# Layernorm, exterior-product causal attention and complex tensor-train feed-forward with residual

A Trainium2 kernel in raw Bass for eight cores, and a series of changes to it. Each change is traced through the code, then its result is given.

Each of eight cores handles four sequences of 2048 tokens, in chunks of four 128-token tiles. TE computes q/k projections, values and output rows in the PSUM bank F through generators (`qk_unit`, `v_unit`, `out_unit`, `bias_unit`) that `pull` advances one unit at a time between attention steps. An attention step writes score tiles of four heads into the four banks of S, SE takes their exponential into one of three `ex` buffers, VE masks diagonal tiles, and TE sums into OA, OB and DN. VE does layernorm and exterior products apart from their inverse roots, which SE takes, and evicts F, OA and OB, GE builds the feed-forward weights and adds the bias rows to the residual, and SY issues loads, stores and DMA transposes. Every cross-engine order is an explicit semaphore count, kept by the class `Sem` and by tables such as `s_free`, `ex_free`, `f_free` and `kv_used`.

## The reference

~~~python
import numpy as np
import jax
import jax.numpy as jnp
def _softmax(x, axis=-1):
    return jax.nn.softmax(x, axis=axis)
def _gelu(x):
    return jax.nn.gelu(x, approximate=True)
def _silu(x):
    return jax.nn.silu(x)
def _sigmoid(x):
    return jax.nn.sigmoid(x)
def _layernorm(x, axis=-1, eps=1e-5):
    m = jnp.mean(x, axis=axis, keepdims=True)
    v = jnp.var(x, axis=axis, keepdims=True)
    return (x - m) / jnp.sqrt(v + eps)
def _scatter_add(tgt, idx, src, axis=0):
    return tgt.at[idx].add(src)
def _segment_sum(src, seg, n):
    return jax.ops.segment_sum(src, seg, n)
kernel_name = 'mk_prb_d1_jaxref_1024_7d342d'
def setup_inputs(seed: int = 0):
    np.random.seed(seed)
    _w = jnp.asarray
    def _L0_attn_setup():
        import jax, jax.numpy as jnp
        import numpy as np
        _PAIRS = [(0, 1), (0, 2), (0, 3), (1, 2), (1, 3), (2, 3)]
        _J6 = jnp.array([[0, 0, 0, 0, 0, 1], [0, 0, 0, 0, -1, 0], [0, 0, 0, 1, 0, 0], [0, 0, 1, 0, 0, 0], [0, -1, 0, 0, 0, 0], [1, 0, 0, 0, 0, 0]], dtype=jnp.float32)
        _SCALE = 6.0 ** (-0.5)
        def exterior(p1, p2):
            parts = [p1[..., i] * p2[..., j] - p1[..., j] * p2[..., i] for i, j in _PAIRS]
            L = jnp.stack(parts, axis=-1)
            n = jnp.maximum(jnp.linalg.norm(L, axis=-1, keepdims=True), 1e-12)
            return L / n
        key = jax.random.key(seed)
        ks = jax.random.split(key, 9)
        B, T, D, H = (2, 2048, 1024, 16)
        s = D ** (-0.5)
        return {'x': jax.random.normal(ks[0], (B, T, D), dtype=jnp.float32), 'W1_q': jax.random.normal(ks[1], (4 * H, D), dtype=jnp.float32) * s, 'W2_q': jax.random.normal(ks[2], (4 * H, D), dtype=jnp.float32) * s, 'W1_k': jax.random.normal(ks[3], (4 * H, D), dtype=jnp.float32) * s, 'W2_k': jax.random.normal(ks[4], (4 * H, D), dtype=jnp.float32) * s, 'W_v': jax.random.normal(ks[5], (D, D), dtype=jnp.float32) * s, 'b_v': jnp.zeros((D,), dtype=jnp.float32), 'W_out': jax.random.normal(ks[6], (D, D), dtype=jnp.float32) * s, 'b_out': jnp.zeros((D,), dtype=jnp.float32)}
    _L0_attn_in = _L0_attn_setup()
    def _L0_ffn_setup():
        import jax, jax.numpy as jnp
        import numpy as np
        OUT_FEATURES = 512
        IN_FEATURES = 512
        def _unfold_tt(G1, G2):
            W = jnp.einsum('abcd,cefg->abefdg', G1, G2)
            return W.reshape(OUT_FEATURES, IN_FEATURES)
        key = jax.random.key(seed)
        ks = jax.random.split(key, 5)
        std = np.sqrt(2.0 / IN_FEATURES).astype(np.float32)
        x = jax.random.normal(ks[0], (8, 4096, 2 * IN_FEATURES), dtype=jnp.float32)
        G1_R = jax.random.uniform(ks[1], (1, 32, 4, 32), jnp.float32, -std, std)
        G2_R = jax.random.uniform(ks[2], (4, 16, 1, 16), jnp.float32, -std, std)
        G1_I = jax.random.uniform(ks[3], (1, 32, 4, 32), jnp.float32, -std, std)
        G2_I = jax.random.uniform(ks[4], (4, 16, 1, 16), jnp.float32, -std, std)
        bias_real = jnp.zeros((OUT_FEATURES,), jnp.float32)
        bias_imag = jnp.zeros((OUT_FEATURES,), jnp.float32)
        return {'x': x, 'G1_R': G1_R, 'G2_R': G2_R, 'G1_I': G1_I, 'G2_I': G2_I, 'bias_real': bias_real, 'bias_imag': bias_imag}
    _L0_ffn_in = _L0_ffn_setup()
    _d = {
        "L0_attn_x": _L0_attn_in["x"],
        "L0_attn_W1_q": _L0_attn_in["W1_q"],
        "L0_attn_W2_q": _L0_attn_in["W2_q"],
        "L0_attn_W1_k": _L0_attn_in["W1_k"],
        "L0_attn_W2_k": _L0_attn_in["W2_k"],
        "L0_attn_W_v": _L0_attn_in["W_v"],
        "L0_attn_b_v": _L0_attn_in["b_v"],
        "L0_attn_W_out": _L0_attn_in["W_out"],
        "L0_attn_b_out": _L0_attn_in["b_out"],
        "L0_ffn_G1_R": _L0_ffn_in["G1_R"],
        "L0_ffn_G2_R": _L0_ffn_in["G2_R"],
        "L0_ffn_G1_I": _L0_ffn_in["G1_I"],
        "L0_ffn_G2_I": _L0_ffn_in["G2_I"],
        "L0_ffn_bias_real": _L0_ffn_in["bias_real"],
        "L0_ffn_bias_imag": _L0_ffn_in["bias_imag"],
    }
    _x0 = _d["L0_attn_x"]
    _d["L0_attn_x"] = jax.random.normal(jax.random.fold_in(jax.random.key(seed), 1), (32, 2048, 1024), dtype=_x0.dtype)
    del _x0
    return _d
def reference(L0_attn_x, L0_attn_W1_q, L0_attn_W2_q, L0_attn_W1_k, L0_attn_W2_k, L0_attn_W_v, L0_attn_b_v, L0_attn_W_out, L0_attn_b_out, L0_ffn_G1_R, L0_ffn_G2_R, L0_ffn_G1_I, L0_ffn_G2_I, L0_ffn_bias_real, L0_ffn_bias_imag):
    def _L0_attn_ref(x, W1_q, W2_q, W1_k, W2_k, W_v, b_v, W_out, b_out):
        import jax, jax.numpy as jnp
        import numpy as np
        _PAIRS = [(0, 1), (0, 2), (0, 3), (1, 2), (1, 3), (2, 3)]
        _J6 = jnp.array([[0, 0, 0, 0, 0, 1], [0, 0, 0, 0, -1, 0], [0, 0, 0, 1, 0, 0], [0, 0, 1, 0, 0, 0], [0, -1, 0, 0, 0, 0], [1, 0, 0, 0, 0, 0]], dtype=jnp.float32)
        _SCALE = 6.0 ** (-0.5)
        def exterior(p1, p2):
            parts = [p1[..., i] * p2[..., j] - p1[..., j] * p2[..., i] for i, j in _PAIRS]
            L = jnp.stack(parts, axis=-1)
            n = jnp.maximum(jnp.linalg.norm(L, axis=-1, keepdims=True), 1e-12)
            return L / n
        B, T, D = x.shape
        H = W1_q.shape[0] // 4
        d_head = D // H
        q1 = (x @ W1_q.T).reshape(B, T, H, 4)
        q2 = (x @ W2_q.T).reshape(B, T, H, 4)
        L_q = exterior(q1, q2)
        k1 = (x @ W1_k.T).reshape(B, T, H, 4)
        k2 = (x @ W2_k.T).reshape(B, T, H, 4)
        L_k = exterior(k1, k2)
        JL_k = L_k @ _J6.T
        scores = jnp.einsum('bqhc,bkhc->bhqk', L_q, JL_k) * _SCALE
        causal = jnp.tril(jnp.ones((T, T), dtype=bool))
        scores = jnp.where(causal, scores, -jnp.inf)
        attn = jax.nn.softmax(scores, axis=-1)
        v = (x @ W_v.T + b_v).reshape(B, T, H, d_head)
        out = jnp.einsum('bhqk,bkhd->bqhd', attn, v).reshape(B, T, D)
        return out @ W_out.T + b_out
    def _L0_ffn_ref(x, G1_R, G2_R, G1_I, G2_I, bias_real, bias_imag):
        import jax, jax.numpy as jnp
        import numpy as np
        OUT_FEATURES = 512
        IN_FEATURES = 512
        def _unfold_tt(G1, G2):
            W = jnp.einsum('abcd,cefg->abefdg', G1, G2)
            return W.reshape(OUT_FEATURES, IN_FEATURES)
        W_real = _unfold_tt(G1_R, G2_R)
        W_imag = _unfold_tt(G1_I, G2_I)
        x_real, x_imag = jnp.split(x, 2, axis=-1)
        out_real = x_real @ W_real.T - x_imag @ W_imag.T + bias_real
        out_imag = x_real @ W_imag.T + x_imag @ W_real.T + bias_imag
        return jnp.concatenate([out_real, out_imag], axis=-1)
    x = L0_attn_x
    xn = _layernorm(x, axis=-1)
    x = x + _L0_attn_ref(xn, L0_attn_W1_q, L0_attn_W2_q, L0_attn_W1_k, L0_attn_W2_k, L0_attn_W_v, L0_attn_b_v, L0_attn_W_out, L0_attn_b_out) + _L0_ffn_ref(xn, L0_ffn_G1_R, L0_ffn_G2_R, L0_ffn_G1_I, L0_ffn_G2_I, L0_ffn_bias_real, L0_ffn_bias_imag)
    return x
~~~

## The kernel

This version passes the check below.

~~~python
import numpy as np
from collections import deque
from contextlib import ExitStack
import concourse.bass as bass
import concourse.mybir as mybir
from concourse.bass import AP
from concourse.bass_utils import run_bass_kernel_spmd
F32 = mybir.dt.float32
BF16 = mybir.dt.bfloat16
AF = mybir.ActivationFunctionType
OP = mybir.AluOpType
AX = mybir.AxisListType
NB = 4
T = 2048
D = 1024
H = 16
CH = 4
NCH = 4
RING = 20
SCALE = 6.0 ** (-0.5)
LN2 = 0.6931471805599453
COMP = [3, 2, 0, 1]
class Sem:
    def __init__(self, stack, nc, name):
        self.h = stack.enter_context(nc.semaphore(name))
        self.n = 0
        self.had = {}
    def inc(self, instr, k=1):
        instr.then_inc(self.h, k)
        self.n += k
        return self.n
    def wait(self, eng, n):
        if n > self.had.get(id(eng), 0):
            eng.wait_ge(self.h, n)
            self.had[id(eng)] = n
def view(t, off, dims, p0=0, np_=128):
    a = t[:]
    row = a.ap[0][0]
    return AP(a.tensor, a.offset + p0 * row + off, [[row, np_]] + [list(d) for d in dims])
def dview(a, off, dims):
    return AP(a.tensor, a.offset + off, [list(d) for d in dims])
def build(nb=NB):
    nc = bass.Bass("TRN2", target_bir_lowering=False, dynamic_dma_scratch_size=4096)
    def din(name, shape):
        return nc.dram_tensor(name, list(shape), F32, kind="ExternalInput").ap()
    x_d = din("x", [nb * T, D])
    wqk_d = din("wqkT", [D, 256])
    wv_d = din("wvT", [D, D])
    wo_d = din("woP", [D, D])
    bv_d = din("bvP", [128, 8])
    bout_d = din("bout", [D])
    bri_d = din("bri", [D])
    g1_d = din("g1x", [2, 32, 128])
    g2_d = din("g2x", [2, 16, 64])
    tri_d = din("c_tri", [128, 256])
    y_d = nc.dram_tensor("y", [nb * T, D], F32, kind="ExternalOutput").ap()
    st = ExitStack()
    def sb(name, cols, dtype):
        return st.enter_context(nc.sbuf_tensor(name, [128, cols], dtype))
    with st:
        wqk = sb("wqk", 8 * 256, BF16)
        wv = sb("wv", 8 * 1024, BF16)
        wo = sb("wo", 8 * 1024, BF16)
        wr = sb("wr", 4 * 512, BF16)
        wi = sb("wi", 4 * 512, BF16)
        wn = sb("wn", 4 * 512, BF16)
        xnT = [sb(f"xnT{i}", CH * 1024, BF16) for i in range(4)]
        vt = sb("vt", RING * 1024, BF16)
        fk = sb("fk", RING * 512, BF16)
        fq = [sb(f"fq{i}", 4 * 512, BF16) for i in range(2)]
        oT = [sb(f"oT{i}", 8 * 512, BF16) for i in range(2)]
        ex = [sb(f"ex{i}", 4 * 512, BF16) for i in range(3)]
        xst = [sb(f"xst{i}", D, F32) for i in range(3)]
        xb = [sb(f"xb{i}", D, F32) for i in range(2)]
        xnb = [sb(f"xnb{i}", D, BF16) for i in range(2)]
        fpad = sb("fpad", 2 * 1024, BF16)
        qks = sb("qks", 8 * 96, F32)
        ua = sb("ua", 4 * 96, F32)
        ub = sb("ub", 4 * 96, F32)
        n2 = sb("n2", 64, F32)
        rn = sb("rn", 64, F32)
        stat = [sb(f"stat{i}", 16, F32) for i in range(2)]
        rden = sb("rden", 512, F32)
        outb = sb("outb", D, F32)
        tri = sb("tri", 256, BF16)
        ones = sb("ones", 32, BF16)
        cvec = sb("cvec", 2, F32)
        bvs = sb("bvs", 8, F32)
        bvh = sb("bvh", 16, BF16)
        def ps(name, cols):
            return st.enter_context(nc.psum_tensor(name, [128, cols], F32))
        S = ps("S", 2048)
        OA = ps("OA", 512)
        OB = ps("OB", 512)
        DN = ps("DN", 512)
        F = ps("F", 512)
        def sem(name):
            return Sem(st, nc, "sem_" + name)
        tS, vS, sS, gS = sem("t"), sem("v"), sem("s"), sem("g")
        d_wqk, d_wo, d_c = sem("wqk"), sem("wo"), sem("c")
        d_wv = [sem(f"wv{i}") for i in range(2)]
        d_tri, d_g2, d_b = sem("tri"), sem("g2"), sem("b")
        d_x = [sem(f"x{i}") for i in range(3)]
        d_xt = [sem(f"xt{i}") for i in range(2)]
        d_f = sem("f")
        d_xb = [sem(f"xb{i}") for i in range(2)]
        d_y = [sem(f"y{i}") for i in range(2)]
        TE, VE, SE, GE, SY = nc.tensor, nc.vector, nc.scalar, nc.gpsimd, nc.sync
        NT = nb * T // 128
        NC = NT // CH
        f_free = [0]
        x_used = [0, 0, 0]
        xt_in = {}
        xnb_free = [None, None]
        xt_used = {}
        f_in = {}
        fpad_free = [None]
        v_in = {}
        o_in = {}
        o_used = {}
        q_used = [0, 0]
        kv_used = {}
        s_free = [0, 0]
        ex_free = [0, 0, 0]
        acc_free = [0, 0]
        xb_in = [0, 0]
        outb_in = [0]
        ffn_in = [0]
        def wait_for(eng, token):
            if token is not None:
                token[0].wait(eng, token[1])
        ident = tri[:, 128:256]
        d_tri.inc(GE.dma_start(tri[:], tri_d), 16)
        d_wqk.inc(GE.dma_start(view(wqk, 0, [[256, 8], [1, 256]]),
                               dview(wqk_d, 0, [[256, 128], [128 * 256, 8], [1, 256]])), 16)
        for half in range(2):
            for q in range(2):
                d_wv[half].inc(GE.dma_start(view(wv, q * 4096 + half * 512, [[1024, 4], [1, 512]]),
                                            dview(wv_d, q * 512 * 1024 + half * 512,
                                                  [[1024, 128], [128 * 1024, 4], [1, 512]])), 16)
        for q in range(4):
            d_wo.inc(GE.dma_start(view(wo, q * 2048, [[1024, 2], [1, 1024]]),
                                  dview(wo_d, q * 256 * 1024, [[1024, 128], [128 * 1024, 2], [1, 1024]])), 16)
        for i in range(3):
            d_x[i].inc(SY.dma_start(xst[i][:], x_d[i * 128:(i + 1) * 128, :]), 16)
        fb = vt[:].bitcast(F32)
        G1O, G2O, TERM = 8 * 512, 8 * 512 + 1024, 8 * 512 + 1536
        def fview(off, dims):
            return dview(fb, off, [list(fb.ap[0])] + dims)
        for ri in range(2):
            for j in range(4):
                d_g2.inc(SY.dma_start(fview(G1O + (ri * 4 + j) * 128, [[1, 128]]),
                                      dview(g1_d[ri], j * 8 * 128, [[128, 8], [0, 16], [1, 128]])), 16)
            d_g2.inc(SY.dma_start(fview(G2O + ri * 64, [[1, 64]]),
                                  dview(g2_d[ri], 0, [[0, 8], [64, 16], [1, 64]])), 16)
        d_c.inc(SY.dma_start(bvs[:], bv_d), 16)
        vS.inc(VE.memset(cvec[:, 0:1], 1e-5))
        vS.inc(VE.memset(cvec[:, 1:2], 20 * LN2))
        vS.inc(VE.memset(ones[:], 1.0))
        vS.inc(VE.memset(fpad[:], 0.0))
        consts = vS.n
        def load_x(t):
            s = t % 3
            if t >= 3:
                vS.wait(SY, x_used[s])
                d_x[s].inc(SY.dma_start(xst[s][:], x_d[t * 128:(t + 1) * 128, :]), 16)
        def ln_stats(t):
            s, q = t % 3, stat[t % 2]
            d_x[s].wait(VE, 16 * (t // 3 + 1))
            vS.inc(VE.bn_stats(q[:, 0:6], xst[s][:, 0:512]))
            vS.inc(VE.bn_stats(q[:, 6:12], xst[s][:, 512:1024]))
            vS.wait(VE, vS.n)
            return vS.inc(VE.bn_aggr(q[:, 12:14], q[:, 0:12]))
        def ln_rstd(t, stats):
            q = stat[t % 2]
            vS.wait(SE, max(stats, consts))
            sS.inc(SE.activation(q[:, 14:15], q[:, 13:14], AF.Ln, bias=cvec[:, 0:1]))
            sS.wait(SE, sS.n)
            return sS.inc(SE.activation(q[:, 15:16], q[:, 14:15], AF.Exp, scale=-0.5))
        def ln_apply(t, rstd, on_pe=False):
            s, q, u = t % 3, stat[t % 2], t % 2
            c = t // CH
            sS.wait(VE, rstd)
            wait_for(VE, xnb_free[u])
            x_used[s] = vS.inc(VE.tensor_scalar(xnb[u][:], xst[s][:], q[:, 12:13], q[:, 15:16],
                                                OP.subtract, OP.mult))
            if on_pe:
                transpose_x(t)
                return
            vS.wait(SY, x_used[s])
            if c >= 4:
                tS.wait(SY, xt_used[c - 4])
            dst = view(xnT[c % 4], (t % CH) * 1024, [[128, 8], [1, 128]])
            xt_in[t] = xnb_free[u] = (d_xt[u], d_xt[u].inc(SY.dma_start_transpose(dst, xnb[u][:]), 16))
        def transpose_pe(p, blocks):
            sS.wait(TE, s_free[p])
            d_tri.wait(TE, 16)
            for k, blk in enumerate(blocks):
                ins = TE.matmul(S[:, p * 1024 + k * 128:p * 1024 + (k + 1) * 128], blk, ident,
                                start=True, stop=True)
            return tS.inc(ins)
        def transpose_x(t):
            p, u = t % 2, t % 2
            vS.wait(TE, x_used[t % 3])
            mm = transpose_pe(p, [xnb[u][:, k * 128:(k + 1) * 128] for k in range(8)])
            xnb_free[u] = (tS, mm)
            tS.wait(SE, mm)
            o = (t % CH) * 1024
            s_free[p] = sS.inc(SE.activation(xnT[t // CH][:, o:o + 1024], S[:, p * 1024:(p + 1) * 1024],
                                             AF.Copy))
            xt_in[t] = (sS, sS.n)
        def transpose_features(t0):
            for j in range(2):
                t, p = t0 + j, j
                mm = transpose_pe(p, [fpad[:, j * 1024 + k * 128:j * 1024 + (k + 1) * 128] for k in range(8)])
                tS.wait(SE, mm)
                sS.inc(SE.activation(view(fq[0], t * 128, [[512, 4], [1, 128]]),
                                     view(S, p * 1024, [[128, 4], [1, 128]]), AF.Copy))
                s_free[p] = sS.inc(SE.activation(fk[:, t * 512:t * 512 + 512],
                                                 S[:, p * 1024 + 512:(p + 1) * 1024], AF.Copy))
            fpad_free[0] = (tS, mm)
            f_in[t0 // 2] = (sS, sS.n)
        def xnT_of(t, kc):
            o = (t % CH) * 1024 + kc * 128
            return xnT[(t // CH) % 4][:, o:o + 128]
        def evicted(n):
            f_free[0] = n
            background()
        def by_columns(lo, hi, stationary, moving, start, stop):
            for j in range(4):
                ins = TE.matmul(F[32 * j:32 * j + 32, lo:hi], stationary[:, 32 * j:32 * j + 32], moving,
                                start=start, stop=stop, tile_position=(0, 32 * j))
            return ins
        def qk_unit(c, p, on_pe=False):
            t0 = c * CH + 2 * p
            d_wqk.wait(TE, 16)
            vS.wait(TE, f_free[0])
            for j in range(2):
                wait_for(TE, xt_in[t0 + j])
                for kc in range(8):
                    ins = by_columns(j * 256, (j + 1) * 256, xnT_of(t0 + j, kc),
                                     wqk[:, kc * 256:(kc + 1) * 256], start=(kc == 0), stop=(kc == 7))
                    if (j, kc) == (1, 7):
                        tS.inc(ins)
                    yield 0.5
            while ext:
                ext.popleft()()
            tS.wait(VE, tS.n)
            vS.inc(VE.tensor_copy(view(qks, 0, [[96, 8], [1, 64]]), view(F, 0, [[64, 8], [1, 64]])))
            n = vS.inc(VE.tensor_copy(view(qks, 64, [[96, 8], [1, 32]]), view(F, 16, [[64, 8], [1, 32]])))
            ext.extend(exterior_pieces(t0, on_pe))
            evicted(n)
        def exterior_pieces(t0, on_pe=False):
            def plane(v, slot, n):
                return view(qks, v * 96 + slot * 16, [[192, 4], [1, n * 16]])
            def plane3(v, slot):
                return view(qks, v * 96 + slot * 16, [[192, 4], [16, 3], [1, 16]])
            def one3(v):
                return view(qks, v * 96, [[192, 4], [0, 3], [1, 16]])
            def first(t, half):
                return view(t, half * 48, [[96, 4], [1, 48]])
            def first3(t, half):
                return view(t, half * 48, [[96, 4], [16, 3], [1, 16]])
            def products():
                vS.wait(VE, f_tok)
                vS.inc(VE.tensor_tensor(first(ua, 0), plane(0, 2, 3), plane(1, 3, 3), OP.mult))
                vS.inc(VE.tensor_tensor(first(ub, 0), plane(0, 3, 3), plane(1, 2, 3), OP.mult))
                vS.inc(VE.tensor_tensor(first3(ua, 1), plane3(0, 1), one3(1), OP.mult))
                vS.inc(VE.tensor_tensor(first3(ub, 1), one3(0), plane3(1, 1), OP.mult))
            def squares():
                vS.wait(VE, vS.n)
                vS.inc(VE.tensor_tensor(ua[:], ua[:], ub[:], OP.subtract))
                vS.wait(VE, vS.n)
                vS.inc(VE.tensor_tensor(ub[:], ua[:], ua[:], OP.mult))
            got = []
            def norms():
                vS.wait(VE, vS.n)
                vS.inc(VE.tensor_reduce(view(n2, 0, [[16, 4], [1, 16]]),
                                        view(ub, 0, [[96, 4], [1, 16], [16, 6]]), AX.X, OP.add))
                vS.wait(VE, vS.n)
                vS.inc(VE.tensor_scalar(n2[:], n2[:], 1e-24, None, OP.max))
                got.append(vS.n)
            def rsqrt():
                vS.wait(SE, max(got[0], consts))
                sS.inc(SE.activation(rn[:], n2[:], AF.Ln, scale=2.0 ** 40))
                sS.wait(SE, sS.n)
                got.append(sS.inc(SE.activation(rn[:], rn[:], AF.Exp, scale=-0.5, bias=cvec[:, 1:2])))
            def scale():
                sS.wait(VE, got[1])
                wait_for(VE, fpad_free[0])
                def heads(off, n):
                    return (view(fpad, off, [[1024, 2], [32, 16], [1, n]]))
                def comps(off, n):
                    return view(ua, off, [[192, 2], [1, 16], [16, n]])
                def rnb(side, n):
                    return view(rn, side * 16, [[32, 2], [1, 16], [0, n]])
                vS.inc(VE.tensor_tensor(heads(0, 6), comps(0, 6), rnb(0, 6), OP.mult))
                vS.inc(VE.tensor_tensor(heads(512, 3), comps(96 + 48, 3), rnb(1, 3), OP.mult))
                vS.inc(VE.tensor_tensor(heads(515, 3), comps(96, 3), rnb(1, 3), OP.mult))
                c = t0 // CH
                if on_pe:
                    vS.wait(TE, vS.n)
                    transpose_features(t0)
                    return
                vS.wait(SY, vS.n)
                tS.wait(SY, q_used[c % 2])
                b = t0 // 16
                if b >= 1:
                    tS.wait(SY, kv_used[b - 1] if t0 % 16 >= CH else kv_used.get(b - 2, 0))
                for j in range(2):
                    t = t0 + j
                    d_f.inc(SY.dma_start_transpose(
                        view(fq[c % 2], (t % CH) * 128, [[512, 4], [1, 128]]),
                        fpad[:, j * 1024:j * 1024 + 512]), 16)
                    d_f.inc(SY.dma_start_transpose(
                        view(fk, (t % RING) * 512, [[128, 4], [1, 128]]),
                        fpad[:, j * 1024 + 512:j * 1024 + 1024]), 16)
                f_in[t0 // 2] = fpad_free[0] = (d_f, d_f.n)
            f_tok = vS.n
            def on_dve(piece):
                def run():
                    piece()
                    return True
                return run
            return [on_dve(products), on_dve(squares), on_dve(norms), rsqrt, on_dve(scale)]
        def v_unit(t, half):
            wait_for(TE, xt_in[t])
            d_wv[half].wait(TE, 32)
            vS.wait(TE, f_free[0])
            for kc in range(8):
                ins = by_columns(0, 512, xnT_of(t, kc),
                                 wv[:, kc * 1024 + half * 512:kc * 1024 + half * 512 + 512],
                                 start=(kc == 0), stop=(kc == 7))
                if kc == 7:
                    tS.inc(ins)
                yield 1.0
            tS.wait(VE, tS.n)
            b = t // 16
            if b >= 1:
                tS.wait(VE, kv_used[b - 1] if t % 16 >= CH else kv_used.get(b - 2, 0))
            if t == 2 * CH:
                gS.wait(VE, ffn_in[0])
            o = (t % RING) * 1024 + half * 512
            v_in[t, half] = vS.inc(VE.tensor_copy(vt[:, o:o + 512], F[:]))
            evicted(v_in[t, half])
        def load_xb(t):
            s = t % 2
            d_y[s].wait(SY, 16 * (t // 2))
            if t < 2:
                vS.wait(SY, outb_in[0])
            d_xb[s].inc(SY.dma_start(xb[s][:], x_d[t * 128:(t + 1) * 128, :]), 16)
            d_xb[s].wait(GE, d_xb[s].n)
            vS.wait(GE, outb_in[0])
            for h in range(2):
                gS.inc(GE.tensor_tensor(xb[s][:, h * 512:(h + 1) * 512], xb[s][:, h * 512:(h + 1) * 512],
                                        outb[:, h * 512:(h + 1) * 512], OP.add))
            xb_in[s] = gS.n
        def out_unit(t, half):
            c, s = t // CH, t % 2
            gS.wait(TE, ffn_in[0])
            vS.wait(TE, f_free[0])
            for kc in range(8):
                w = (wr, wi)[half] if kc < 4 else (wn, wr)[half]
                by_columns(0, 512, xnT_of(t, kc), w[:, (kc % 4) * 512:(kc % 4) * 512 + 512],
                           start=(kc == 0), stop=False)
                yield 1.0
            vS.wait(TE, o_in[c])
            d_wo.wait(TE, 64)
            for gs in range(8):
                o = gs * 512 + (t % CH) * 128
                ins = by_columns(0, 512, oT[c % 2][:, o:o + 128],
                                 wo[:, gs * 1024 + half * 512:gs * 1024 + half * 512 + 512],
                                 start=False, stop=(gs == 7))
                if gs == 7:
                    tS.inc(ins)
                yield 1.0
            tS.wait(VE, tS.n)
            xt_used[c] = o_used[c] = tS.n
            gS.wait(VE, xb_in[s])
            cols = slice(half * 512, half * 512 + 512)
            n = vS.inc(VE.tensor_tensor(xb[s][:, cols], F[:], xb[s][:, cols], OP.add))
            if half == 1:
                vS.wait(SY, vS.n)
                d_y[s].inc(SY.dma_start(y_d[t * 128:(t + 1) * 128, :], xb[s][:]), 16)
                if t + 2 < NT:
                    later.append(lambda: load_xb(t + 2))
            evicted(n)
        def ffn_weights():
            d_g2.wait(GE, d_g2.n)
            for ri in range(2):
                for j in range(4):
                    for c in range(4):
                        a = fview(G1O + (ri * 4 + j) * 128 + c * 32, [[1, 32], [0, 16]])
                        b = fview(G2O + ri * 64 + c * 16, [[0, 32], [1, 16]])
                        if c > 0:
                            gS.inc(GE.tensor_tensor(fview(TERM + 512, [[16, 32], [1, 16]]), a, b, OP.mult))
                            gS.wait(GE, gS.n)
                            dst = fview(TERM, [[1, 512]]) if c < 3 else (wr, wi)[ri][:, j * 512:(j + 1) * 512]
                            gS.inc(GE.tensor_tensor(dst, fview(TERM, [[1, 512]]), fview(TERM + 512, [[1, 512]]),
                                                    OP.add))
                        else:
                            gS.inc(GE.tensor_tensor(fview(TERM, [[16, 32], [1, 16]]), a, b, OP.mult))
                        gS.wait(GE, gS.n)
            ffn_in[0] = gS.inc(GE.tensor_scalar(wn[:], wi[:], -1.0, None, OP.mult))
        def bias_unit():
            d_c.wait(VE, 16)
            vS.inc(VE.tensor_copy(bvh[:, 0:8], bvs[:]))
            vS.wait(VE, vS.n)
            vS.inc(VE.tensor_tensor(bvh[:, 8:16], bvs[:], bvh[:, 0:8], OP.subtract))
            vS.wait(VE, vS.n)
            vS.inc(VE.tensor_copy(view(vt, 18 * 1024, [[128, 16], [1, 128]]), view(bvh, 0, [[1, 16], [0, 128]])))
            tok = vS.n
            for s, src in enumerate((bout_d, bri_d)):
                d_b.inc(SY.dma_start(xb[s][:], dview(src, 0, [[0, 128], [1, 1024]])), 16)
            d_wo.wait(TE, 64)
            vS.wait(TE, tok)
            for half in range(2):
                vS.wait(TE, f_free[0])
                for k in range(16):
                    ins = TE.matmul(F[:], vt[:, 18 * 1024 + k * 128:18 * 1024 + k * 128 + 128],
                                    wo[:, (k % 8) * 1024 + half * 512:(k % 8) * 1024 + half * 512 + 512],
                                    start=(k == 0), stop=(k == 15))
                    if k == 15:
                        tS.inc(ins)
                    yield 1.0
                cols = slice(half * 512, half * 512 + 512)
                d_b.wait(VE, 32)
                vS.inc(VE.tensor_tensor(outb[:, cols], xb[0][:, cols], xb[1][:, cols], OP.add))
                tS.wait(VE, tS.n)
                vS.wait(VE, vS.n)
                evicted(vS.inc(VE.tensor_tensor(outb[:, cols], F[:], outb[:, cols], OP.add)))
            outb_in[0] = vS.n
            load_xb(0)
            load_xb(1)
        def shape(c, kt):
            return max(kt - 4 * (c % NCH), 0) * 128
        def in_pairs(c, kt):
            return c % NCH >= 2 and shape(c, kt) < 256
        def scores(i, c, g, kt, m0, heads):
            b, w = c // NCH, c % NCH
            t = 16 * b + kt
            off = shape(c, kt)
            pairs = range(m0 // 2, (m0 + heads) // 2)
            sS.wait(TE, max(s_free[p] for p in pairs))
            wait_for(TE, f_in[max(t // 2, (16 * b + 4 * w + 3) // 2)])
            for m in range(m0, m0 + heads):
                o = (t % RING) * 512 + g * 128
                ins = TE.matmul(S[:, m * 512 + off:(m + 1) * 512],
                                fk[32 * m:32 * m + 6, o:o + 128],
                                fq[c % 2][32 * m:32 * m + 6, g * 512 + off:(g + 1) * 512],
                                start=True, stop=True, tile_position=(32 * m, 0))
            q_used[c % 2] = tS.inc(ins)
            tS.wait(SE, tS.n)
            tS.wait(SE, ex_free[i % 3])
            dims = [[512, heads], [1, 512 - off]]
            n = sS.inc(SE.activation(view(ex[i % 3], m0 * 512 + off, dims), view(S, m0 * 512 + off, dims),
                                     AF.Exp, scale=SCALE))
            for p in pairs:
                s_free[p] = n
        def mask(i, c, g, kt, tok):
            sS.wait(VE, tok[1])
            d_tri.wait(VE, 16)
            blk = view(ex[i % 3], shape(c, kt), [[512, 4], [1, 128]])
            return (vS, vS.inc(VE.tensor_tensor(blk, blk, view(tri, 0, [[0, 4], [1, 128]]), OP.mult)))
        def sums(i, c, g, kt, tok):
            b, w = c // NCH, c % NCH
            t = 16 * b + kt
            last = 4 * w + 3
            off = shape(c, kt)
            wait_for(TE, tok)
            vS.wait(TE, v_in[t, g // 2])
            if kt == 0:
                vS.wait(TE, acc_free[0])
                sS.wait(TE, acc_free[1])
            e = ex[i % 3]
            for part, acc in enumerate((OA, OB, DN)):
                for m in range(4):
                    o = (t % RING) * 1024 + (4 * g + m) * 64 + part * 32
                    ins = TE.matmul(acc[32 * m:32 * m + 32, off:512],
                                    ones[:, 0:32] if part == 2 else vt[:, o:o + 32],
                                    e[:, m * 512 + off:(m + 1) * 512],
                                    start=(kt == 0), stop=(kt == last), tile_position=(0, 32 * m))
            ex_free[i % 3] = tS.inc(ins)
            if kt == last and g == 3 and w == NCH - 1:
                kv_used[b] = tS.n
        def reciprocals():
            tS.wait(SE, tS.n)
            vS.wait(SE, acc_free[0])
            acc_free[1] = sS.inc(SE.activation(rden[:], DN[:], AF.Ln))
            sS.wait(SE, sS.n)
            return sS.inc(SE.activation(rden[:], rden[:], AF.Exp, scale=-1.0))
        def normalize(c, g, mm, r):
            tS.wait(VE, mm)
            sS.wait(VE, r)
            tS.wait(VE, o_used.get(c - 2, 0))
            for part, acc in enumerate((OA, OB)):
                o = (2 * g + part) * 512
                vS.inc(VE.tensor_tensor(oT[c % 2][:, o:o + 512], acc[:], rden[:], OP.mult))
            acc_free[0] = vS.n
            if g == 3:
                o_in[c] = vS.n
        ext = deque()
        lns = deque()
        later = deque()
        pieces_at_once = [1]
        def background():
            for _ in range(pieces_at_once[0]):
                for lane in [lane for lane in (ext, lns) if lane]:
                    if lane.popleft()():
                        break
        def ln_pipeline(tiles, on_pe=False):
            stats, rstd = {}, {}
            tiles = list(tiles)
            def first(t):
                def piece():
                    stats[t] = ln_stats(t)
                    return True
                return piece
            def second(t, follower):
                def piece():
                    rstd[t] = ln_rstd(t, stats[t])
                    if follower is not None:
                        stats[follower] = ln_stats(follower)
                    return follower is not None
                return piece
            def third(t):
                def piece():
                    ln_apply(t, rstd[t], on_pe)
                    if t + 3 < NT:
                        if on_pe:
                            load_x(t + 3)
                        else:
                            later.append(lambda: load_x(t + 3))
                    return True
                return piece
            out = [first(tiles[0])]
            for t, follower in zip(tiles, tiles[1:] + [None]):
                out += [second(t, follower), third(t)]
            return out
        vS.wait(TE, consts)
        ffn_weights()
        for piece in ln_pipeline(range(CH), True):
            piece()
        for p in range(2):
            for _ in qk_unit(0, p, True):
                pass
            while ext:
                ext.popleft()()
        lns.extend(ln_pipeline(range(CH, 2 * CH), True))
        for half in range(2):
            for t in range(CH):
                for _ in v_unit(t, half):
                    pass
        while lns:
            lns.popleft()()
        def chunk_units(c):
            nxt, prev = c + 1, c - 1
            qk = [qk_unit(nxt, p) for p in range(2)] if nxt < NC else []
            vs = deque(v_unit(nxt * CH + t, h) for t in range(CH) for h in range(2)) if nxt < NC else deque()
            outs = deque(out_unit(prev * CH + t, h) for t in range(CH) for h in range(2)) if c else deque()
            cost = 8.0 * len(qk) + 8.0 * len(vs) + 16.0 * len(outs) + (32.0 if c == 0 else 0.0)
            units = deque()
            if c == 0:
                units.extend([qk[0], *[vs.popleft() for _ in range(4)], qk[1], *vs, bias_unit()])
            elif not qk:
                units.extend(outs)
            else:
                units.extend([qk[0], vs.popleft(), vs.popleft()])
                while outs:
                    units.append(outs.popleft())
                    if vs:
                        units.append(vs.popleft())
                    if len(outs) == 6:
                        units.append(qk[1])
            return units, cost
        pend = deque()
        ends = deque()
        i = 0
        def pull(units, state, target):
            while units and state[0] < target:
                try:
                    state[0] += next(units[0])
                except StopIteration:
                    units.popleft()
                    return
        def finish_sums(p):
            sums(*p)
            _, c, g, kt, _ = p
            if kt == 4 * (c % NCH) + 3:
                mm = tS.n
                ends.append((c, g, mm, reciprocals()))
        def quotas(c, steps, cost):
            def of(kt):
                return (512 - shape(c, kt)) / 512
            act = [of(kt) * 1.72 + (0.34 if in_pairs(c, kt) else 0.87) + (1.2 if kt == 1 else 0.0)
                   for _, kt in steps]
            pe = [5 * of(kt) + 2.0 if in_pairs(c, kt) else 4 * of(kt) + 1.5 for _, kt in steps]
            least = [12.0 if kt == 1 else 0.0 for _, kt in steps]
            low, high = 0.0, 100.0
            for _ in range(60):
                r = (low + high) / 2
                q = [max(x, r * a - p) for a, p, x in zip(act, pe, least)]
                low, high = (r, high) if sum(q) < cost else (low, r)
            return q
        for c in range(NC):
            w = c % NCH
            units, cost = chunk_units(c)
            pieces_at_once[0] = 2 if c == 0 else 1
            if c + 2 < NC:
                lns.extend(ln_pipeline(range((c + 2) * CH, (c + 3) * CH)))
            steps = [(g, kt) for g in range(4) for kt in range(4 * w + 4)]
            quota = quotas(c, steps, cost)
            state, target = [0.0], 0.0
            for k, (g, kt) in enumerate(steps):
                pairs = in_pairs(c, kt)
                scores(i, c, g, kt, 0, 2 if pairs else 4)
                if quota[k] > 9.0 and k >= 2:
                    pull(units, state, target + 0.45 * quota[k])
                if len(pend) == 2:
                    finish_sums(pend.popleft())
                if pairs:
                    scores(i, c, g, kt, 2, 2)
                if pend and pend[-1][3] >= 4 * (pend[-1][1] % NCH):
                    p = pend.pop()
                    pend.append(p[:4] + (mask(*p),))
                pend.append((i, c, g, kt, (sS, sS.n)))
                target += quota[k]
                if ends and c < NC - 1:
                    pull(units, state, target - 0.3 * quota[k])
                while ends:
                    normalize(*ends.popleft())
                pull(units, state, target)
                if later and k % 2 == 1:
                    later.popleft()()
                i += 1
            while units:
                pull(units, state, 1e9)
            for lane in (ext, lns):
                while lane:
                    lane.popleft()()
            while later:
                later.popleft()()
        p = pend.pop()
        pend.append(p[:4] + (mask(*p),))
        while pend:
            finish_sums(pend.popleft())
        while ends:
            normalize(*ends.popleft())
        for t in range(CH):
            for half in range(2):
                for _ in out_unit((NC - 1) * CH + t, half):
                    pass
            while later:
                later.popleft()()
        for s in range(2):
            d_y[s].wait(SY, d_y[s].n)
    return nc
def kernel(L0_attn_x, L0_attn_W1_q, L0_attn_W2_q, L0_attn_W1_k, L0_attn_W2_k,
           L0_attn_W_v, L0_attn_b_v, L0_attn_W_out, L0_attn_b_out,
           L0_ffn_G1_R, L0_ffn_G2_R, L0_ffn_G1_I, L0_ffn_G2_I,
           L0_ffn_bias_real, L0_ffn_bias_imag):
    def f32(a):
        return np.asarray(a, dtype=np.float32)
    x = np.ascontiguousarray(f32(L0_attn_x))
    sides = [(f32(L0_attn_W1_q), f32(L0_attn_W2_q)), (f32(L0_attn_W1_k), f32(L0_attn_W2_k))]
    cols = [m.reshape(H, 4, D)[:, i, :] for side in sides for m in side for i in COMP]
    wqkT = np.ascontiguousarray(np.concatenate(cols, axis=0).T)
    wvT = np.ascontiguousarray(f32(L0_attn_W_v).T)
    feat = np.array([(4 * g + m) * 64 + s * 32 + d
                     for g in range(4) for s in range(2) for m in range(4) for d in range(32)])
    woP = np.ascontiguousarray(f32(L0_attn_W_out).T[feat])
    bvP = np.ascontiguousarray(f32(L0_attn_b_v)[feat].reshape(8, 128).T)
    bout = np.ascontiguousarray(f32(L0_attn_b_out))
    bri = np.concatenate([f32(L0_ffn_bias_real), f32(L0_ffn_bias_imag)])
    g1x = np.stack([np.ascontiguousarray(f32(a)[0].transpose(2, 1, 0).reshape(32, 128))
                    for a in (L0_ffn_G1_R, L0_ffn_G1_I)])
    g2x = np.stack([np.ascontiguousarray(f32(a)[:, :, 0, :].transpose(2, 0, 1).reshape(16, 64))
                    for a in (L0_ffn_G2_R, L0_ffn_G2_I)])
    c_tri = np.concatenate([(np.arange(128)[None, :] >= np.arange(128)[:, None]).astype(np.float32),
                            np.eye(128, dtype=np.float32)], axis=1)
    shared = dict(wqkT=wqkT, wvT=wvT, woP=woP, bvP=bvP, bout=bout, bri=bri, g1x=g1x, g2x=g2x, c_tri=c_tri)
    nc = build(NB)
    in_maps = []
    for core in range(8):
        m = dict(shared)
        m["x"] = np.ascontiguousarray(x[core * NB:(core + 1) * NB].reshape(NB * T, D))
        in_maps.append(m)
    res = run_bass_kernel_spmd(nc, in_maps, core_ids=list(range(8)))
    return np.concatenate([np.asarray(r["y"], dtype=np.float32).reshape(NB, T, D) for r in res.results], axis=0)
~~~

## The check

Each version is built for the chip and then run in the instruction-level simulator with its race detector on. The run must end, and the outputs must be finite and agree with the reference within bounds. A version can fail by a data race (a PSUM bank conflict among them), a semaphore race, a deadlock, NaN or inf, wrong values, a read of memory that it has not written, or a refusal by the build. The simulator fills memory that was never written with NaN and refuses most reads of bytes that still belong to an earlier tile.

## Change 1, to the kernel above

~~~diff
--- before.py
+++ after.py
@@ -238,8 +238,8 @@
             for j in range(2):
                 wait_for(TE, xt_in[t0 + j])
                 for kc in range(8):
-                    ins = by_columns(j * 256, (j + 1) * 256, xnT_of(t0 + j, kc),
-                                     wqk[:, kc * 256:(kc + 1) * 256], start=(kc == 0), stop=(kc == 7))
+                    ins = TE.matmul(F[:, j * 256:(j + 1) * 256], xnT_of(t0 + j, kc),
+                                    wqk[:, kc * 256:(kc + 1) * 256], start=(kc == 0), stop=(kc == 7))
                     if (j, kc) == (1, 7):
                         tS.inc(ins)
                     yield 0.5
~~~

In qk_unit, the four 32-column matmuls that by_columns issued for each kc become a single full-width matmul into the same 256-column half of F. Two things are to be checked: whether the j = 0 sums in F survive the start=True matmul of the j = 1 group, and whether the one tS increment at (1, 7) covers every write to F that the copies into qks read.

F holds 512 fp32 columns, one 2 KiB bank. The j = 0 group writes columns 0:256 with eight matmuls, kc 0 to 7; the j = 1 group then writes 256:512 with eight more. The `start=True` matmul at (1, 0) clears written bits over the whole bank in all four quadrants, but the Trainium skill's page "PSUM — Partial Sum Buffer" states that only bits are cleared and data stay. Matmul (0, 7) precedes it on TE, and no later matmul of this unit adds into 0:256, so the cleared bits there are never consulted. The j = 0 sums survive. The 128 stationary columns of `xnT_of(t0 + j, kc)` fill partitions 0 to 127.

`tS.inc(ins)` sits on the sixteenth matmul. Matmuls complete in program order, so its increment implies the other fifteen. Matmuls issued between yields can only raise `tS.n`, so `tS.wait(VE, tS.n)` includes this increment before both `tensor_copy` calls read F. The next unit writes F only after `f_free[0]`, the second copy's count.

Verdict: it passes the check.

Result: the version passed the check.

## Change 2, on top of change 1

~~~diff
--- before.py
+++ after.py
@@ -226,11 +226,6 @@
         def evicted(n):
             f_free[0] = n
             background()
-        def by_columns(lo, hi, stationary, moving, start, stop):
-            for j in range(4):
-                ins = TE.matmul(F[32 * j:32 * j + 32, lo:hi], stationary[:, 32 * j:32 * j + 32], moving,
-                                start=start, stop=stop, tile_position=(0, 32 * j))
-            return ins
         def qk_unit(c, p, on_pe=False):
             t0 = c * CH + 2 * p
             d_wqk.wait(TE, 16)
@@ -328,9 +323,9 @@
             d_wv[half].wait(TE, 32)
             vS.wait(TE, f_free[0])
             for kc in range(8):
-                ins = by_columns(0, 512, xnT_of(t, kc),
-                                 wv[:, kc * 1024 + half * 512:kc * 1024 + half * 512 + 512],
-                                 start=(kc == 0), stop=(kc == 7))
+                ins = TE.matmul(F[:], xnT_of(t, kc),
+                                wv[:, kc * 1024 + half * 512:kc * 1024 + half * 512 + 512],
+                                start=(kc == 0), stop=(kc == 7))
                 if kc == 7:
                     tS.inc(ins)
                 yield 1.0
@@ -361,16 +356,16 @@
             vS.wait(TE, f_free[0])
             for kc in range(8):
                 w = (wr, wi)[half] if kc < 4 else (wn, wr)[half]
-                by_columns(0, 512, xnT_of(t, kc), w[:, (kc % 4) * 512:(kc % 4) * 512 + 512],
-                           start=(kc == 0), stop=False)
+                TE.matmul(F[:], xnT_of(t, kc), w[:, (kc % 4) * 512:(kc % 4) * 512 + 512],
+                          start=(kc == 0), stop=False)
                 yield 1.0
             vS.wait(TE, o_in[c])
             d_wo.wait(TE, 64)
             for gs in range(8):
                 o = gs * 512 + (t % CH) * 128
-                ins = by_columns(0, 512, oT[c % 2][:, o:o + 128],
-                                 wo[:, gs * 1024 + half * 512:gs * 1024 + half * 512 + 512],
-                                 start=False, stop=(gs == 7))
+                ins = TE.matmul(F[:], oT[c % 2][:, o:o + 128],
+                                wo[:, gs * 1024 + half * 512:gs * 1024 + half * 512 + 512],
+                                start=False, stop=(gs == 7))
                 if gs == 7:
                     tS.inc(ins)
                 yield 1.0
~~~

The helper by_columns is removed, and v_unit and out_unit issue one full-width matmul into F[:] where they had issued four column tiles. Two things are to be checked: whether no remaining code calls by_columns, and whether out_unit's accumulation in F runs unbroken from start at kc == 0 to stop at gs == 7 while other matmuls are issued between its yields.

In the version it starts from, `by_columns` has three call sites: one in `v_unit` and two in `out_unit`. `qk_unit` and `bias_unit` already call `TE.matmul` directly. The diff replaces all three, so the removed name is not looked up anywhere. Each stationary operand is 128 columns wide and each moving operand 512, so one matmul fills all 128 partitions of F's single bank, with the same start and stop arguments.

`out_unit` issues sixteen matmuls into `F[:]`: kc 0 to 7, then gs 0 to 7. Only kc == 0 has `start=True`; it clears the bank's written bits and overwrites, and the other fifteen add. Between yields, `scores` writes S, and `sums` writes OA, OB and DN; the PE transposes are all issued before the main loop. Their `start=True` matmuls clear bits in those banks only. `pull` advances `units[0]` until it is exhausted, so a second unit cannot enter F midway. The accumulation is unbroken. The increment at gs == 7 follows all sixteen in TE's completion order, and VE waits for it before reading F.

Verdict: it passes the check.

Result: the version passed the check.

## Change 3, on top of change 2

~~~diff
--- before.py
+++ after.py
@@ -429,29 +429,28 @@
             load_xb(1)
         def shape(c, kt):
             return max(kt - 4 * (c % NCH), 0) * 128
-        def in_pairs(c, kt):
-            return c % NCH >= 2 and shape(c, kt) < 256
-        def scores(i, c, g, kt, m0, heads):
+        def span(c, kt, half):
+            return max(shape(c, kt), 256 * half), 256 * half + 256
+        def scores(i, c, g, kt, half):
+            lo, hi = span(c, kt, half)
+            if lo >= hi:
+                return
             b, w = c // NCH, c % NCH
             t = 16 * b + kt
-            off = shape(c, kt)
-            pairs = range(m0 // 2, (m0 + heads) // 2)
-            sS.wait(TE, max(s_free[p] for p in pairs))
+            sS.wait(TE, s_free[half])
             wait_for(TE, f_in[max(t // 2, (16 * b + 4 * w + 3) // 2)])
-            for m in range(m0, m0 + heads):
+            for m in range(4):
                 o = (t % RING) * 512 + g * 128
-                ins = TE.matmul(S[:, m * 512 + off:(m + 1) * 512],
+                ins = TE.matmul(S[:, m * 512 + lo:m * 512 + hi],
                                 fk[32 * m:32 * m + 6, o:o + 128],
-                                fq[c % 2][32 * m:32 * m + 6, g * 512 + off:(g + 1) * 512],
+                                fq[c % 2][32 * m:32 * m + 6, g * 512 + lo:g * 512 + hi],
                                 start=True, stop=True, tile_position=(32 * m, 0))
             q_used[c % 2] = tS.inc(ins)
             tS.wait(SE, tS.n)
             tS.wait(SE, ex_free[i % 3])
-            dims = [[512, heads], [1, 512 - off]]
-            n = sS.inc(SE.activation(view(ex[i % 3], m0 * 512 + off, dims), view(S, m0 * 512 + off, dims),
-                                     AF.Exp, scale=SCALE))
-            for p in pairs:
-                s_free[p] = n
+            dims = [[512, 4], [1, hi - lo]]
+            s_free[half] = sS.inc(SE.activation(view(ex[i % 3], lo, dims), view(S, lo, dims),
+                                                AF.Exp, scale=SCALE))
         def mask(i, c, g, kt, tok):
             sS.wait(VE, tok[1])
             d_tri.wait(VE, 16)
@@ -587,9 +586,9 @@
         def quotas(c, steps, cost):
             def of(kt):
                 return (512 - shape(c, kt)) / 512
-            act = [of(kt) * 1.72 + (0.34 if in_pairs(c, kt) else 0.87) + (1.2 if kt == 1 else 0.0)
+            act = [of(kt) * 1.72 + 0.17 * (2 if of(kt) > 0.5 else 1) + (1.2 if kt == 1 else 0.0)
                    for _, kt in steps]
-            pe = [5 * of(kt) + 2.0 if in_pairs(c, kt) else 4 * of(kt) + 1.5 for _, kt in steps]
+            pe = [4 * of(kt) + 2.0 for _, kt in steps]
             least = [12.0 if kt == 1 else 0.0 for _, kt in steps]
             low, high = 0.0, 100.0
             for _ in range(60):
@@ -607,14 +606,12 @@
             quota = quotas(c, steps, cost)
             state, target = [0.0], 0.0
             for k, (g, kt) in enumerate(steps):
-                pairs = in_pairs(c, kt)
-                scores(i, c, g, kt, 0, 2 if pairs else 4)
+                scores(i, c, g, kt, 0)
+                if len(pend) == 2:
+                    finish_sums(pend.popleft())
                 if quota[k] > 9.0 and k >= 2:
                     pull(units, state, target + 0.45 * quota[k])
-                if len(pend) == 2:
-                    finish_sums(pend.popleft())
-                if pairs:
-                    scores(i, c, g, kt, 2, 2)
+                scores(i, c, g, kt, 1)
                 if pend and pend[-1][3] >= 4 * (pend[-1][1] % NCH):
                     p = pend.pop()
                     pend.append(p[:4] + (mask(*p),))
~~~

Each score step is now split into two 256-column halves over all four heads, instead of into head pairs, and s_free is indexed by that half. Two things are to be checked: whether TE never writes one half of an S bank while SE reads the other half, and whether s_free[half] covers every earlier read of those columns, the copies in transpose_x included.

S has four banks of 512 columns, and `scores` writes `S[:, m * 512 + lo:m * 512 + hi]` for m 0 to 3, so each half touches all four banks. In step 0 the half 1 matmuls wait for `s_free[1]`, which does not include the Exp over half 0. TE can write a bank that SE is reading in the same quadrants. This place fails, yet an earlier pair of instructions already conflicts.

`transpose_x` keeps `s_free[p]` for columns p * 1024 to (p + 1) * 1024, so p = 1 means banks 2 and 3. Before the loop, `s_free[0]` is the copy of t = 6 and `s_free[1]` the copy of t = 7. The first `scores`, half 0, waits for `s_free[0]` and `f_in[1]`, both older than the copy of t = 7. Its m = 2 matmul writes `S[:, 1024:1280]` while SE may still be copying columns 1024:2048 into `xnT[1]`. This matmul precedes half 1 on TE, and the copy precedes the Exp on SE, so this is met first: an unordered write and read of bank 2.

Verdict: it fails with a data race.

Result: the version failed with a data race.

~~~text
PsumBankConflict: PSUM bank conflict (core 0): Activation READ(S) and the earlier PE WRITE(S) both use PSUM bank 2, partitions 0-31, and nothing orders them: the earlier instruction is PE instruction #195 and engine Activation is only synchronized with PE instructions through #192. Two engines may not access one 2048-byte PSUM bank within the same 32-partition quadrant at the same time, reads included and whether or not their bytes overlap (here partitions 0-127 on PE and 0-127 on Activation): the bank is one single-ported RAM per partition and the hardware does not arbitrate. On trn2 the NEFF runs to completion and NRT reports TRAINIUM_NC_ERROR_TYPE_PSUM_COLLISION (NRT_EXEC_COMPLETED_WITH_ERR, code 1004), a colliding read can return corrupted data and a colliding Activation or DVE write is mostly dropped; measured for every pairing of a PE write, an Activation read or write and a DVE read or write in one block, clean across quadrants and across banks. Order the two with a semaphore wait, or put them on different banks. (neuron-cc's scheduler fences such pairs, in a pass concourse does not run; Tile serializes the accesses to each PSUM bank.)
[cut]
~~~

## Change 4, on top of change 2

~~~diff
--- before.py
+++ after.py
@@ -381,20 +381,30 @@
                     later.append(lambda: load_xb(t + 2))
             evicted(n)
         def ffn_weights():
+            fb = vt[:].bitcast(F32)
+            g1o, g2o, to = 8 * 512, 8 * 512 + 1024, 8 * 512 + 1536
+            def fview(off, dims):
+                return dview(fb, off, [list(fb.ap[0])] + dims)
+            for ri in range(2):
+                for j in range(4):
+                    d_g2.inc(SY.dma_start(fview(g1o + (ri * 4 + j) * 128, [[1, 128]]),
+                                          dview(g1_d[ri], j * 8 * 128, [[128, 8], [0, 16], [1, 128]])), 16)
+                d_g2.inc(SY.dma_start(fview(g2o + ri * 64, [[1, 64]]),
+                                      dview(g2_d[ri], 0, [[0, 8], [64, 16], [1, 64]])), 16)
             d_g2.wait(GE, d_g2.n)
             for ri in range(2):
                 for j in range(4):
                     for c in range(4):
-                        a = fview(G1O + (ri * 4 + j) * 128 + c * 32, [[1, 32], [0, 16]])
-                        b = fview(G2O + ri * 64 + c * 16, [[0, 32], [1, 16]])
+                        a = fview(g1o + (ri * 4 + j) * 128 + c * 32, [[1, 32], [0, 16]])
+                        b = fview(g2o + ri * 64 + c * 16, [[0, 32], [1, 16]])
                         if c > 0:
-                            gS.inc(GE.tensor_tensor(fview(TERM + 512, [[16, 32], [1, 16]]), a, b, OP.mult))
+                            gS.inc(GE.tensor_tensor(fview(to + 512, [[16, 32], [1, 16]]), a, b, OP.mult))
                             gS.wait(GE, gS.n)
-                            dst = fview(TERM, [[1, 512]]) if c < 3 else (wr, wi)[ri][:, j * 512:(j + 1) * 512]
-                            gS.inc(GE.tensor_tensor(dst, fview(TERM, [[1, 512]]), fview(TERM + 512, [[1, 512]]),
+                            dst = fview(to, [[1, 512]]) if c < 3 else (wr, wi)[ri][:, j * 512:(j + 1) * 512]
+                            gS.inc(GE.tensor_tensor(dst, fview(to, [[1, 512]]), fview(to + 512, [[1, 512]]),
                                                     OP.add))
                         else:
-                            gS.inc(GE.tensor_tensor(fview(TERM, [[16, 32], [1, 16]]), a, b, OP.mult))
+                            gS.inc(GE.tensor_tensor(fview(to, [[16, 32], [1, 16]]), a, b, OP.mult))
                         gS.wait(GE, gS.n)
             ffn_in[0] = gS.inc(GE.tensor_scalar(wn[:], wi[:], -1.0, None, OP.mult))
         def bias_unit():
~~~

Inside ffn_weights, local definitions of fb, fview and the offsets are added, together with loads of g1_d and g2_d into vt that increment d_g2; the setup code above is unchanged. Two things are to be checked: whether d_g2.wait(GE, d_g2.n) covers every load that GE's products read, and whether all DMA writes to the same bytes of vt are ordered with one another.

The setup code issues, for each of two `ri`, four loads of `g1_d` and one of `g2_d`: ten DMAs, raising `d_g2` to 160. `ffn_weights` issues ten more before its wait, so `d_g2.wait(GE, d_g2.n)` waits for 320. That number needs all sixteen increments of all twenty DMAs, so every load has landed before GE's first product. This place holds.

The new `g1o`, `g2o` and `to` equal G1O, G2O and TERM, so both sets target the same bytes of vt. The first pair is ri = 0, j = 0: both write 128 fp32 columns from offset 4096. SY issues the second set after the first with no wait on `d_g2` or any other semaphore between. The Trainium skill's page "DMA: Bandwidth & Descriptors" states that a later DMA on one queue may finish its write before an earlier one; the ordering that it gives a kernel author is a wait on the first DMA's completion semaphore. The two writes to vt are unordered, which is a data race. On a chip both carry identical bytes and GE reads after 320, so the values would not be harmed; the check's rule is broken.

Verdict: it fails with a data race.

Result: the version failed with a data race.

~~~text
RaceCondition: Single-core race (core 0)
WRITE(vt) without proper synchronization with prior op WRITE(vt) that updates sem_g2 to 16, but this WRITE only waited on sem_g2 >= 0. Both are SDMA packets (numbered per (queue, engine) ring, over the whole run, in the order their producers registered them): prior is packets on HWDGE queue of SP (qSPDynamicHW) engines 0,1,2,3,4,5,6,7 (#3 on engine 0); current is packets on HWDGE queue of SP (qSPDynamicHW) engines 0,1,2,3,4,5,6,7 (#14 on engine 0): same ring (engine 0), but no packet from #3 up to (not including) #14 carries DMB or WB, and a bit on the later packet itself orders nothing before [cut]
[cut]
~~~
